# A change to a kernel

A Trainium2 kernel in raw Bass. Each change is traced through the code before it is run; then its result is given, and at the end why.

## The inputs

The reference program's inputs, by name, type and shape:

~~~text
L0_attn_x: float32 [4, 1024, 256]
L0_attn_Wq: float32 [256, 256]
L0_attn_Wk: float32 [256, 256]
L0_attn_Wv: float32 [256, 256]
L0_attn_Wf1: float32 [256, 32]
L0_attn_Wf2: float32 [32, 256]
L0_attn_Wbeta: float32 [256, 8]
L0_attn_Wog1: float32 [256, 32]
L0_attn_Wog2: float32 [32, 256]
L0_attn_norm_w: float32 [256]
L0_attn_Wo: float32 [256, 256]
L0_ffn_w1: float32 [8, 1024, 256]
L0_ffn_w2: float32 [8, 256, 512]
L0_ffn_router_w: float32 [8, 256]
~~~

## The kernel

This version passes the check below. Parts that the changes do not touch are left out, as marked.

~~~python
import numpy as np
from contextlib import ExitStack
from dataclasses import dataclass
import concourse.bass as bass
from concourse import mybir
F32 = mybir.dt.float32
I32 = mybir.dt.int32
U32 = mybir.dt.uint32
ALU = mybir.AluOpType
ACT = mybir.ActivationFunctionType
AX = mybir.AxisListType
P = 128
BATCH, SEQ, DIM = 4, 1024, 256
TOKENS = BATCH * SEQ
KCH = DIM // P
EXPERTS, INNER, TOPK = 8, 512, 2
# ... lines 17 to 19 left out
SLOTS = TOKENS * TOPK // P + EXPERTS - 1
# ... lines 21 to 30 left out
GROUPS = 4
GT = TOKENS // P // GROUPS
LEAD, CHOSEN = 2, GROUPS - 1
HEADS, HD = 8, 32
HQ = P // HD
CHAINS = (HEADS // HQ) * BATCH
RANK = 32
# ... lines 38 to 41 left out
PT = CT * UN
# ... lines 43 to 46 left out
LOW, PAIR = 3, 2
# ... lines 48 to 52 left out
FG = 2 * RANK + HEADS
# ... lines 54 to 116 left out
class Routing(Counting):
    def __init__(self, table, lasting, sb, sem, banks, rw, ident, rows, slot_u):
        super().__init__(lasting, sem("r_own"))
        self.rw, self.ident, self.lower = rw, ident, lasting["lower"]
# ... lines 121 to 124 left out
        self.prob, self.rank, self.both, self.slot, self.pick = (
            sb(n, [P, GT, EXPERTS]) for n in ("prob", "rank", "both", "slot", "pick"))
# ... lines 127 to 131 left out
        (self.s_stat, self.s_var, self.s_ln, self.s_std, self.s_xn, self.s_tr, self.s_xt, self.s_gate, self.s_sub, self.s_exp,
         self.s_both, self.s_cnt, self.s_rows) = (
            sem("r_" + n) for n in "stat var ln std xn tr xt gate sub exp both cnt rows".split())
# ... lines 135 to 191 left out
    def rank_vector(self, dve, g):
# ... lines 193 to 205 left out
        dve.tensor_scalar(r.both[:, :, :], r.rank[:, :, :], float(TOPK), None, ALU.is_lt).then_inc(r.s_both, 1)
# ... lines 207 to 235 left out
        before = r.p_c[g][0].rearrange("p (i e) -> p i e", e=EXPERTS)
# ... lines 237 to 252 left out
    def std_scalar(self, act, g):
# ... lines 254 to 256 left out
        act.activation(self.rstd[:, :], self.rstd[:, :], ACT.Exp, scale=-0.5).then_inc(self.s_std, 1)
# ... lines 258 to 273 left out
    def gate_tensor(self, pe, g, counts=None):
        r, b = self, g % len(self.rows)
        def gate(i):
            n = GT * g + i
            pe.wait_ge(r.s_xt, n + 1)
            if i == 0 and g > 1:
                pe.wait_ge(r.s_sub, g - 1)
            for k in range(KCH):
                t = pe.matmul(r.p_g[g][:, i * EXPERTS:(i + 1) * EXPERTS], r.xt[n % 2][:, k, :], r.rw[:, k, :], start=(k == 0), stop=(k == KCH - 1))
            t.then_inc(r.s_gate, 1)
        for i in range(GT):
# ... lines 285 to 288 left out
            for k in range(KCH):
                t = pe.transpose(r.p_t[n % 2][:, k * P:(k + 1) * P], r.rows[b][:, i, k * P:(k + 1) * P], r.ident[:, :])
            t.then_inc(r.s_tr, 1)
            if i > 0:
                gate(i - 1)
            if i == GT // 2 and counts is not None:
                r.count_tensor(pe, counts)
        gate(GT - 1)
    def late_turn_tensor(self, pe, g, q):
# ... lines 298 to 300 left out
        for i in range(2):
            for k in range(KCH):
                t = pe.transpose(r.late[:, i * DIM + k * P:i * DIM + (k + 1) * P], r.rows[b][:, 2 * q + i, k * P:(k + 1) * P], r.ident[:, :])
# ... lines 304 to 310 left out
    def late_gate_tensor(self, pe, g, q):
        r, n = self, GT * g + 2 * q
        pe.wait_ge(r.s_xt, n + 2)
        for i in range(2):
            for k in range(KCH):
                t = pe.matmul(r.p_g[g][:, (2 * q + i) * EXPERTS:(2 * q + i + 1) * EXPERTS], r.xt[i][:, k, :], r.rw[:, k, :], start=(k == 0), stop=(k == KCH - 1))
            t.then_inc(r.s_gate, 1)
    def count_tensor(self, pe, g):
# ... lines 319 to 322 left out
        flat = r.both[:, :, :].rearrange("p i e -> p (i e)")
# ... lines 324 to 329 left out
class Table:
    def __init__(self, sb, sem, groups):
        self.full = (groups * (TOKENS // GROUPS) * TOPK - EXPERTS * (P - 1)) // (2 * P) * 2
# ... lines 333 to 389 left out
    def rest_entries_vector(self, dve, r):
# ... lines 391 to 395 left out
        rest = t.tile_f[0:1, t.full:SLOTS]
        link(dve.tensor_scalar(rest, rest, t.used[0:1, 0:1], float(t.full), ALU.add, ALU.subtract))
        dve.tensor_copy(t.tile[:, t.full:SLOTS], rest).then_inc(t.s_tab, 1)
# ... lines 399 to 404 left out
def spare_rows(eng, empty, xs, s):
    for m in range(SPARE_TILES):
        eng.dma_start(xs[XS_SPARE + m * P:XS_SPARE + (m + 1) * P, :], empty[:, :]).then_inc(s, 16)
def ffn_first(nc, tag, x_in, x1, a, xs, pool_sems):
    with ExitStack() as ctx:
# ... lines 410 to 415 left out
        psum = [ctx.enter_context(nc.psum_tensor(f"{tag}_bank{i}", [P, 512], F32)) for i in range(8)]
        consts, lasting = constants(sb, SHARED)
        ident, rw = lasting["ident"], sb("rw", [P, KCH, EXPERTS])
# ... lines 419 to 421 left out
        s_x = [sem(f"x{g}") for g in range(GROUPS)]
        x = [sb(f"x{i}", [P, GT, DIM]) for i in range(GROUPS)]
# ... lines 424 to 427 left out
        r = Routing(table, lasting, sb, sem, (psum[0:2], p_g, p_c), rw, ident, [sb(f"rows{i}", [P, GT, XW]) for i in range(GROUPS)],
                    [sb(f"slot_u{i}", [P, TOPK, GT], U32) for i in range(GROUPS)])
        def first_sync(sp):
            for g in range(GROUPS):
                for b in range(BATCH):
                    sp.dma_start(x[g][:, 2 * b:2 * b + 2, :], x_in[b * SEQ + g * PT:b * SEQ + (g + 1) * PT, :].rearrange("(i p) d -> p i d", p=P)).then_inc(s_x[g], 16)
# ... lines 434 to 436 left out
            for g in range(GROUPS):
                sp.wait_ge(s_x[g], 16 * BATCH)
                for b in range(BATCH):
# ... lines 440 to 443 left out
            sp.wait_ge(s_copy, 16 * BATCH * LEAD)
# ... lines 445 to 448 left out
        def first_vector(dve):
            for g in range(CHOSEN + 1):
                dve.wait_ge(s_x[g], 16 * BATCH)
# ... lines 452 to 480 left out
        def first_gpsimd(pool):
# ... lines 482 to 486 left out
            pool.wait_ge(s_copy, 16 * BATCH * GROUPS)
# ... lines 488 to 490 left out
        late = Late(r, CHOSEN, x[CHOSEN], s_x[CHOSEN], s_cst, 16 * 2, s_init, SPARE_TILES, empty, 16 * TOPK * GT * LEAD,
                    [LEAD, CHOSEN], Slots(None, None, 0, 1, 6, 8, 9, 13))
        experts(nc, sb, sem, psum, a, ident, table, wts, xs, x1, pool_sems, first, late, ahead)
        clear(nc, sems)
def ffn_second(nc, tag, a, table, x2, out, xs, pool_sems):
    with ExitStack() as ctx:
# ... lines 497 to 502 left out
        psum = [ctx.enter_context(nc.psum_tensor(f"{tag}_bank{i}", [P, 512], F32)) for i in range(8)]
        consts, lasting = constants(sb, SHARED)
        ident, rw, s_copy = lasting["ident"], sb("rw", [P, KCH, EXPERTS]), sem("copy")
        s_cst, s_x, s_init = sem("cst"), sem("x"), sem("init")
        x, empty = sb("x", [P, GT, DIM]), sb("empty", [P, XW])
        table.room(sb, sem)
        r = Routing(table, lasting, sb, sem, (psum[0:2], [late_gate(psum)], [late_counts(psum)]), rw, ident,
# ... lines 510 to 514 left out
        def next_sync(sp, load):
# ... lines 516 to 518 left out
            for b in range(BATCH):
                sp.dma_start(x[:, 2 * b:2 * b + 2, :], token_rows(x2, b * SEQ + CHOSEN * PT, PT // P)).then_inc(s_x, 16)
# ... lines 521 to 525 left out
        def first_gpsimd(pool):
            pool.wait_ge(s_cst, 16 * 2)
            table.empty(pool, empty, lasting["part"][:, 0:1])
            pool.wait_ge(s_x, 16 * BATCH)
        def copy_out(sp):
            for g in range(GROUPS):
                rows = slice(g * TOKENS // GROUPS, (g + 1) * TOKENS // GROUPS)
                sp.dma_start(out[rows, :].rearrange("(p i) d -> p (i d)", p=P),
                             x2[rows, :].rearrange("(p i) d -> p (i d)", p=P)).then_inc(s_copy, 16)
            sp.wait_ge(s_copy, 16 * GROUPS)
        wts = Weights(sb, sem)
        first = Front(first_sync, next_sync, None, first_scalar, first_tensor, first_gpsimd)
        late = Late(r, 0, x, s_x, s_cst, 16 * 2, s_init, 0, empty, 16 * TOPK * GT * PASSES,
                    [0], Slots(2, 4, 6, 7, 12, 14, 15, 19))
        ahead = [sb(f"ahead{i}", [P, XW])[:, :] for i in range(AHEAD)]
        experts(nc, sb, sem, psum, a, ident, table, wts, xs, x2, pool_sems, first, late, ahead, copy_out)
# ... lines 542 to 555 left out
class Late:
# ... lines 557 to 559 left out
    s_x: object
# ... lines 561 to 578 left out
class Weights:
    def __init__(self, sb, sem):
        self.w1, self.w2 = sb("w1", [P, EXPERTS * KCH * 2 * INNER]), sb("w2", [P, EXPERTS * ICH * DIM])
        self.s = sem("w")
    def load(self, sp, a, which):
        for e in which:
            if e > 0:
                sp.wait_ge(self.s, 32 * e)
            sp.dma_start(self.w1[:, e * 2048:(e + 1) * 2048].rearrange("p (k f) -> p k f", k=KCH), a["w1t"][e]).then_inc(self.s, 16)
# ... lines 588 to 590 left out
def experts(nc, sb, sem, psum, a, ident, table, wts, xs, total, pool_sems, first_of, late, rows_ahead, finish=None):
    rows = [sb(f"tile{i}", [P, XW]) for i in range(2)]
    ahead = len(rows_ahead)
    rowsT = [sb(f"tileT{i}", [P, KCH * P]) for i in range(2)]
# ... lines 595 to 600 left out
    half_now = [[sb(f"{n}{i}", [P, KCH, INNER]) for i in range(2)] for n in ("gate_now", "up_now")]
# ... lines 602 to 607 left out
    s_xT, s_xTs, s_first, s_place, s_wt = sem("xT"), sem("xTs"), sem("first"), sem("place"), sem("wt")
# ... lines 609 to 615 left out
    def arrived(eng, m, j, b):
        if early(m, ahead - 2):
            eng.wait_ge(s_ahead[m], 16)
        else:
            eng.wait_ge(s_in[b], 16 * j + (16 - 8 * ahead))
    def fetch(eng, copy, m, b, half):
        e = eng.value_load(table.expert[0:1, bass.ds(m, 1)], min_val=0, max_val=EXPERTS - 1)
        eng.wait_ge(wts.s, e * 32 + 32)
        src = w1[:, :].rearrange("p (e k s f) -> p e k s f", e=EXPERTS, k=KCH, s=2)[:, bass.ds(e, 1), :, half, :]
        copy(half_now[half][b][:, :, :], src.rearrange("p e k f -> p (e k) f")).then_inc(s_now[half], 1)
    with nc.Block() as block:
        @block.sync
        def _(sp):
# ... lines 629 to 639 left out
            if first_of.next_sync is not None:
# ... lines 641 to 654 left out
            if finish is not None:
# ... lines 656 to 659 left out
        def _(pe):
            def turn_rows(m, j, b):
# ... lines 662 to 664 left out
                for k in range(KCH):
                    t = pe.transpose(p_x[:, k * P:(k + 1) * P], tile(m, b)[:, k * P:(k + 1) * P], ident[:, :])
                t.then_inc(s_xT, 1)
            def up(m, b, half):
# ... lines 669 to 673 left out
                bank = (p_g if half == 0 else p_u)[b]
                for i in range(ICH):
                    for k in range(KCH):
                        t = pe.matmul(bank[:, i * P:(i + 1) * P],
                                      half_now[half][b][:, k, i * P:(i + 1) * P],
                                      rowsT[b][:, k * P:(k + 1) * P], start=(k == 0), stop=(k == KCH - 1))
# ... lines 680 to 725 left out
        def _(act):
            def route(m):
                if at.moments is not None and m == at.moments + 1:
# ... lines 729 to 737 left out
            def step(m, b, last=False):
# ... lines 739 to 747 left out
                act.activation(inner[b][:, :], p_g[b][:, :], ACT.Silu).then_inc(s_silu, 1)
# ... lines 749 to 764 left out
        def _(dve):
# ... lines 766 to 793 left out
            def route(m):
                if m == at.stats:
                    dve.wait_ge(late.s_x, 16 * BATCH)
                    dve.wait_ge(late.s_cst, late.constants)
                if at.stats is not None and at.stats <= m < at.stats + 2:
# ... lines 799 to 824 left out
            if first_of.vector is not None:
# ... lines 826 to 839 left out
        def _(pool):
            def step(m, j, b):
# ... lines 842 to 845 left out
                pool.indirect_dma_start(total, bass.IndirectOffsetOnAxis(ap=place[b][:, 0:1], axis=0), yout[b][:, :], None,
# ... lines 847 to 866 left out
def attn_constants():
# ... lines 868 to 870 left out
    for g in range(2):
        sel[g * HQ + p // HD, g, p] = -1.0
# ... lines 873 to 875 left out
class Setup:
# ... lines 877 to 879 left out
    vector_end: object
# ... lines 881 to 883 left out
def attn(nc, x1, x2, xs, w, f_scr, table, pool_sems):
    cst = w
    with ExitStack() as ctx:
# ... lines 887 to 889 left out
        psum = [ctx.enter_context(nc.psum_tensor(f"at_bank{i}", [P, 512], F32)) for i in range(2)]
# ... lines 891 to 893 left out
        wq, wk, wv, wo = (last(n, [P, KCH, DIM]) for n in ("wq", "wk", "wv", "wo"))
        nw, rw = last("nw", [P, KCH]), last("rw", [P, KCH, EXPERTS])
        wcat = last("wcat", [P, KCH, FG])
        wrank = last("wrank", [P, DIM])
        consts, lasting = constants(last, sum(CONSTS.values()))
        ident, headsum, headcol = (lasting[n] for n in ("ident", "headsum", "headcol"))
# ... lines 900 to 908 left out
        fg = last("fg", [FG, BATCH * PT])
        kept_rows, kept_slots = last("kept_rows", [P, GT, XW]), last("kept_slots", [P, TOPK, GT], U32)
        xT = gt[:, :, :].rearrange("p (k c) t -> p k (c t)", k=KCH)
        S = last("S", [P, CHAINS, HD])
# ... lines 913 to 915 left out
        s_w, s_const, s_init, s_stat, *s_x = kept
        begin = ctx.enter_context(ExitStack())
        first_rows = {n: begin.enter_context(nc.sbuf_tensor(f"begin_{n}", [P, BATCH * PT // P, DIM], F32)) for n in ("xa", "ya")}
        first_rows["stats"] = begin.enter_context(nc.sbuf_tensor("begin_stats", [P, BATCH * PT // P, 6], F32))
        loads = 16 * 10
        def setup_sync(sp):
            for b in range(BATCH):
                sp.dma_start(first_rows["xa"][:, 2 * b:2 * b + 2, :], token_rows(x1, b * SEQ, PT // P)).then_inc(s_x[b // 2], 16)
            sp.dma_start(consts[:, :], cst["consts"]).then_inc(s_const, 16)
            for dst, src in ((wcat, "wcat"), (wk, "wk"), (rw, "rwt")):
                sp.dma_start(dst[:, :, :], w[src]).then_inc(s_w, 16)
            sp.dma_start(nw[:, :], w["nw"]).then_inc(s_w, 16)
            sp.wait_ge(s_w, loads)
        def setup_scalar(act):
# ... lines 930 to 935 stand in the diff
        def setup_vector(dve):
            dve.memset(epsk[:, :], EPS)
            dve.memset(eps4[:, :], 4 * EPS)
            dve.memset(mask[:, :], 1.0).then_inc(s_init, 1)
            dve.wait_ge(s_init, 1)
            dve.memset(mask[:, :].rearrange("p (u s) -> p u s", s=GS)[:, :, 0:1], 0.0)
            dve.memset(S[:, :, :], 0.0)
            xa, stats = first_rows["xa"], first_rows["stats"]
            for h in range(2):
                dve.wait_ge(s_x[h], 16 * BATCH // 2)
                for i in range(h * BATCH * PT // P // 2, (h + 1) * BATCH * PT // P // 2):
                    dve.bn_stats(stats[:, i, :], xa[:, i, :]).then_inc(s_stat, 1)
            dve.wait_ge(s_stat, BATCH * PT // P)
        def setup_vector_end(dve):
# ... lines 950 to 955 left out
            for c in range(KCH):
                dve.tensor_scalar(wo[:, c, :], wo[:, c, :], nw[:, c:c + 1], None, ALU.mult)
            Routing.start(dve, table, lasting)
        setup = Setup(setup_sync, setup_scalar, setup_vector, setup_vector_end, s_const, s_w, loads)
# ... lines 960 to 968 left out
        def routing(sb, sem, banks):
            return Routing(table, lasting, sb, sem, banks, rw, ident, [kept_rows], [kept_slots])
# ... lines 971 to 974 left out
        def rows(sb, z, b, begins):
            b["o"], b["xr"] = sb("o", [P, CHAINS, PT], at=z), sb("xr", [P, BATCH * PT // P, DIM], at=z)
            if begins:
                b["xa"], b["ya"] = (sb(n, [P, BATCH * PT // P, DIM], at=z) for n in ("xa", "ya"))
                b["stats"] = sb("stats", [P, BATCH * PT // P, 6], at=z)
        def one(tag, s, nxt):
            scope, sb, sem, sems = emission(tag)
            with scope:
                b = fetched(sem)
                decays_and_triangles(nc, sb, sem, psum, s, env, nxt is None)
                with ExitStack() as z:
                    rows(sb, z, b, nxt is not None)
# ... lines 987 to 990 left out
        with scope:
            between(nc, sb, sem, psum, None, 0, env, {"o": None, "xr": None, **first_rows}, routing, setup)
# ... lines 993 to 998 left out
QUARTERS = [(g, c) for g in range(2) for c in range(2)]
BY_TIME = [(g, c) for c in range(2) for g in range(2)]
def both(t, g, c):
    return t[:, g * BATCH + 2 * c:g * BATCH + 2 * c + 2, :].rearrange("p c t -> p (c t)")
def between(nc, sb, sem, psum, prev, nxt, env, z, routing, setup=None):
    (x2, xs, wq, wk, wo, wcat, wrank, ident, headsum, epsk, eps4, k, q, kb, gt, xT, fg, lf, table, pool_sems) = (
        env[n] for n in ("x2 xs wq wk wo wcat wrank ident headsum epsk eps4 k q kb gt xT fg lf table pool_sems").split())
    o, xr, xa, ya, stats = (z[n] for n in ("o", "xr", "xa", "ya", "stats"))
    ends, begins = prev is not None, nxt is not None
    routes = ends and begins
    NT = BATCH * PT // P
# ... lines 1010 to 1013 left out
    with ExitStack() as scope:
# ... lines 1015 to 1021 left out
        s_fg, s_fgc, s_bt, s_beta = sem("fg"), sem("fgc"), sem("bt"), sem("beta")
        s_mm, s_ev, s_lv, s_rv = sem("mm"), sem("ev"), sem("lv"), sem("rv")
# ... lines 1024 to 1030 left out
        with nc.Block() as block:
            @block.sync
            def _(sp):
                stores = 0
                if setup is not None:
                    setup.sync(sp)
                if ends:
                    for b in range(BATCH):
# ... lines 1039 to 1044 left out
            def _(pool):
                if ends:
                    for j, (g, c) in enumerate(BY_TIME):
                        pool.wait_ge(s_y, j + 1)
                        pool.tensor_tensor(sqy[j][:, :], both(o, g, c), both(o, g, c), ALU.mult).then_inc(s_sqy, 1)
                if begins:
                    for j, (g, c) in enumerate(QUARTERS):
                        pool.wait_ge(s_ev, j + 1)
                        pool.tensor_tensor(sqk[j][:, :], both(k, g, c), both(k, g, c), ALU.mult).then_inc(s_sq, 1)
            @block.tensor
            def _(pe):
                def job(j):
                    t, w, g, c = JOBS[j]
                    if j >= 3:
                        pe.wait_ge(s_ev, j - 2)
                    for kc in range(KCH):
                        i = pe.matmul(psum[j % 3][:, :], w[:, kc, g * P:(g + 1) * P], xT[:, kc, c * 512:(c + 1) * 512],
                                      start=(kc == 0), stop=(kc == KCH - 1))
                    i.then_inc(s_mm, 1)
                if setup is not None:
                    pe.wait_ge(setup.s_const, 16)
                for first in (0, 2):
# ... lines 1067 to 1069 left out
                    for i in range(2 * first, 2 * first + 4) if begins else ():
# ... lines 1071 to 1073 left out
                        for c in range(KCH):
                            t = pe.transpose(psum[i % 2][:, c * P:(c + 1) * P], xn[:, i, c * P:(c + 1) * P], ident[:, :])
                        t.then_inc(s_tr, 1)
                if begins:
                    if setup is not None:
                        pe.wait_ge(setup.s_w, setup.loads)
                    for c in range(2):
                        pe.wait_ge(s_xt, NT // 2 * (c + 1))
                        for kc in range(KCH):
                            t = pe.matmul(psum[2 + c][0:FG, :], wcat[:, kc, :], xT[:, kc, c * 512:(c + 1) * 512],
                                          start=(kc == 0), stop=(kc == KCH - 1))
                        t.then_inc(s_fg, 1)
                if ends:
                    for i in range(NT):
# ... lines 1088 to 1092 left out
                        for g in range(2):
                            t = pe.matmul(psum[i % 2][:, 0:DIM], o[:, g * BATCH + b, half * P:(half + 1) * P], wo[:, g, :], start=(g == 0), stop=(g == 1))
                        t.then_inc(s_wo, 1)
                if begins:
                    pe.wait_ge(s_fgc, 2)
                    for j, (g, c) in enumerate(QUARTERS):
                        if ends:
                            pe.wait_ge(s_ly, j + 1)
                        pe.matmul(psum[4 + j][:, :], wrank[0:RANK, g * P:(g + 1) * P], fg[0:RANK, c * 512:(c + 1) * 512],
# ... lines 1102 to 1109 left out
                if begins:
                    for j in range(4, 8):
                        job(j)
                    for j in range(4):
                        pe.wait_ge(s_sq, j + 1)
                        pe.wait_ge(s_ev, min(j + 5, 8))
# ... lines 1116 to 1119 left out
                    for j, (g, c) in enumerate(QUARTERS):
                        pe.wait_ge(s_lf, j + 1)
                        pe.matmul(psum[4 + j][:, :], wrank[2 * RANK:FG, g * P:(g + 1) * P], fg[2 * RANK:FG, c * 512:(c + 1) * 512],
                                  start=True, stop=True).then_inc(s_bb, 1)
            @block.scalar
            def _(act):
                def job(j):
                    t, w, g, c = JOBS[j]
                    act.wait_ge(s_mm, j + 1)
                    act.activation(both(t, g, c), psum[j % 3][:, :], ACT.Silu).then_inc(s_ev, 1)
                def turn(i):
                    act.wait_ge(s_tr, i + 1)
                    act.copy(xT[:, :, i * P:(i + 1) * P], psum[i % 2][:, 0:DIM].rearrange("p (k t) -> p k t", k=KCH)).then_inc(s_xt, 1)
                act.preload_act_table_set("natural_log_exp_and_others")
                if setup is not None:
                    setup.scalar(act)
                if begins:
# ... lines 1137 to 1139 left out
                    act.activation(rstd[:, :], rstd[:, :], ACT.Exp, scale=-0.5).then_inc(s_std, 1)
                def spread(j):
                    act.wait_ge(s_ssy, j + 1)
                    act.activation(ry[j][:, :], psum[4 + j][:, :], ACT.Ln, bias=eps4[:, 0:1], scale=1.0 / HD).then_inc(s_ly, 1)
                def inverse_root(j):
                    act.wait_ge(s_ly, j + 1)
                    act.activation(ry[j][:, :], ry[j][:, :], ACT.Exp, scale=-0.5).then_inc(s_ry, 1)
                def decayed(j):
                    act.wait_ge(s_a, j + 1)
                    act.activation(lg[j][:, :], lg[j][:, :], ACT.Exp, scale=-1.0).then_inc(s_e, 1)
# ... lines 1150 to 1152 left out
                for first in (0, 2):
                    if ends and (first == 0 or not begins):
                        spread(first)
                        spread(first + 1)
# ... lines 1157 to 1160 left out
                    if ends and first == 2 and begins:
                        spread(2)
                        spread(3)
# ... lines 1164 to 1166 left out
                if begins:
                    for c in range(2):
                        act.wait_ge(s_fg, c + 1)
                        act.copy(fg[:, c * 512:(c + 1) * 512], psum[2 + c][0:FG, :]).then_inc(s_fgc, 1)
# ... lines 1171 to 1178 left out
                elif begins:
# ... lines 1180 to 1183 left out
                if begins:
# ... lines 1185 to 1188 left out
                    act.activation(fg[2 * RANK:FG, :], fg[2 * RANK:FG, :], ACT.Tanh, scale=0.5).then_inc(s_bt, 1)
# ... lines 1190 to 1192 left out
                    for first in (0, 2):
# ... lines 1194 to 1197 left out
                        for j in two:
                            act.wait_ge(s_n1, j + 1)
                            act.activation(rn[j][:, :], rn[j][:, :], ACT.Exp, scale=-0.5).then_inc(s_n2, 1)
            @block.vector
            def _(dve):
# ... lines 1203 to 1207 left out
                def log_f(j):
                    g, c = QUARTERS[j]
                    dve.wait_ge(s_l, j + 1)
                    dve.scalar_tensor_tensor(
                        out=lf[:, g * BATCH + 2 * c:g * BATCH + 2 * c + 2, :].rearrange("p c (u s) -> p (c u) s", s=GS)[:, :, 1:GS],
                        in0=psum[4 + j][:, :].rearrange("p (u t) -> p u t", t=CT), scalar=0.0,
                        in1=lg[j][:, :].rearrange("p (u t) -> p u t", t=CT), op0=ALU.min, op1=ALU.subtract).then_inc(s_lf, 1)
                if setup is not None:
                    setup.vector(dve)
# ... lines 1217 to 1226 left out
                for first in (0, 2):
                    if ends:
                        for g, c in BY_TIME[first:first + 2]:
                            dve.scalar_tensor_tensor(out=both(o, g, c), in0=both(gt, g, c), scalar=1.0, in1=both(o, g, c), op0=ALU.add, op1=ALU.mult).then_inc(s_y, 1)
# ... lines 1231 to 1237 left out
                if ends:
                    for j, (g, c) in enumerate(BY_TIME):
                        dve.wait_ge(s_ry, j + 1)
                        dve.tensor_tensor(both(o, g, c), both(o, g, c), ry[j][:, :], ALU.mult).then_inc(s_yn, 1)
                    for i in range(NT + 1):
                        if i < NT:
                            dve.wait_ge(s_wo, i + 1)
                            dve.tensor_tensor(xr[:, i, :], xr[:, i, :], psum[i % 2][:, 0:DIM], ALU.add).then_inc(s_out, 1)
                        if i > 0 and routes:
                            dve.wait_ge(s_out, i)
                            r.stats_vector(dve, xr, i - 1)
                if routes:
                    r.moments_vector(dve, 0)
                    r.norm_vector(dve, 0, xr)
                    for j in range(3):
                        log_f(j)
# ... lines 1254 to 1259 stand in the diff
                    dve.wait_ge(s_bt, 1)
                    dve.tensor_scalar(fg[2 * RANK:FG, :], fg[2 * RANK:FG, :], 1.0, None, ALU.add).then_inc(s_beta, 1)
                    for j, (g, c) in enumerate(QUARTERS):
                        dve.wait_ge(s_n2, j + 1)
                        dve.tensor_tensor(both(k, g, c), both(k, g, c), rn[j][:, :], ALU.mult).then_inc(s_kn, 1)
# ... lines 1265 to 1272 stand in the diff
    HALVES = CHAINS // 2
    with ExitStack() as outer:
        a_sb = sb("a_sb", [P, CHAINS * UN, PAIR * RW], at=outer)
        a_top = sb("a_top", [P, CHAINS * UN, RW], at=outer)
        s_tk, s_tst = sem("tk"), [sem(f"tst{i}") for i in range(2)]
        fsum = [sb(f"fsum{i}", [P, UN // 4 * FE], at=outer) for i in range(2)]
        tk = sb("tk", [P, HQ, FE], at=outer)
        def chain(n):
            return n // 2 + HALVES * (n % 2)
        def regroup(sp, n):
# ... lines 1283 to 1285 left out
        with ExitStack() as scope:
# ... lines 1287 to 1327 left out
            with nc.Block() as block:
                @block.vector
                def _(dve):
# ... lines 1331 to 1342 left out
                    def differences(n):
# ... lines 1344 to 1347 left out
                        for l, T in enumerate(LEVELS[:LOW]):
# ... lines 1349 to 1387 left out
                def _(pool):
                    def two(t, c):
                        return t[:, c, :].rearrange("p (n r) -> p n r", r=2)
                    for n in range(CHAINS):
# ... lines 1392 to 1395 left out
                        both = qb[:, :, c, :].rearrange("p a (n r) -> p n a r", r=2)
# ... lines 1397 to 1408 left out
                        pool.tensor_tensor(out[:, :, 0:4].rearrange("p n (a r) -> p n a r", r=2), kf2.unsqueeze(2).to_broadcast([P, NB, 2, 2]), both, ALU.mult)
# ... lines 1410 to 1418 left out
                def _(act):
# ... lines 1420 to 1435 left out
                    def exps(n):
# ... lines 1437 to 1440 left out
                        for l in (1, 2, 0):
                            T = LEVELS[l]
                            act.activation(level(E, l)[:, :, 0:T], level(d[b], l)[:, :, 0:T], ACT.Exp, scale=-1.0)
# ... lines 1444 to 1486 left out
                def _(pe):
                    def tiles(bank, u0, lo, hi):
                        for uu in range(UN // 2):
                            for h in range(HQ):
                                r = slice(HD * h, HD * h + HD)
                                t = pe.matmul(bank[r, uu * 2 * RW:(uu + 1) * 2 * RW],
# ... lines 1493 to 1517 left out
                def _(sp):
                    for n in range(CHAINS):
# ... lines 1520 to 1522 left out
                        for x in range(4):
                            sp.dma_start(f_scr[chain(n), :, x * UN // 4 * FE:(x + 1) * UN // 4 * FE],
                                         fsum[n % 2][x * HD:x * HD + HQ, :]).then_inc(s_tst[n % 2], 16)
# ... lines 1526 to 1529 left out
def invert(nc, scope, sb, sem, psum, s, env, a_sb, a_top, tk, s_tk):
    ident, ta, mask, xT, fg, wv, wrank, v, gt = (env[n] for n in "ident ta mask xT fg wv wrank v gt".split())
    def tb(name, shape):
        return sb(name, shape, at=scope)
    ng, tm = tb("ng", [P, HQ * HS]), tb("tm", [P, HQ * HS])
    aq = tb("aq", [P, CT, HQ, SUB])
    zz, pr = tb("zz", [P, HQ * CT * CT]), tb("pr", [P, 3, HQ * CT * CT])
    s_zero, s_one, s_tp, s_ev, s_fine = sem("zero"), sem("one"), sem("tp"), sem("gev"), sem("fine")
    s_diag, s_aq, s_tc, s_bk, s_bke = sem("diag"), sem("aq"), sem("tc"), sem("bk"), sem("bke")
    s_inv, s_val, s_vale, s_acc = sem("inv"), sem("val"), sem("vale"), sem("acc")
    VALUES = [(t, g, c) for t in (v, gt) for g, c in QUARTERS]
    KEYS, GROUPS = 4 * LOW, 6 * LOW
    SIZES = (2, 4, 8, 16)
    SMALL = sum(2 * (2 * m - 1) for m in SIZES[:-1])
    TERMS = (0, 1, 2, 3, 5, 7, 9, 11, 15, 13)
    FORMED = (1, 2, 3, 7, 10, 13, 16, 19, 21, 22)
    PRODUCT, PARTS = FORMED[-1], len(TERMS)
    ring = [pr[:, i, :] for i in range(3)] + [zz[:, :]] + [
        a_top[:, :, :].rearrange("p g x -> p (g x)")[:, i * HQ * CT * CT:(i + 1) * HQ * CT * CT] for i in range(3)]
    def term(x):
        return ring[x % len(ring)].rearrange("p (b j i) -> p b j i", b=HQ, j=CT)
# ... lines 1551 to 1557 stand in the diff
    tc = a_sb[:, :, :].rearrange("p g c -> p (g c)")[:, 0:SUB * HQ * SUB].rearrange("p (j h i) -> p j h i", j=SUB, h=HQ)
    def place(n):
        return (LOW - 1 - n // 4, n % 4) if n < KEYS else (LOW - 1 - (n - KEYS) // 2, 4 + n % 2)
    def column(n, cc):
        level, x = place(n)[0], 4 * place(n)[1] + cc
        return a_sb[:, :, (level - 1) * RW + x] if level > 0 else a_top[:, :, x]
    def runs(n):
        level, gq = place(n)
        T = LEVELS[level]
        out = []
        per = 2 * T if gq < 4 else T
        base = 4 * (gq if gq < 4 else gq - 4)
        cc = 0
        while cc < 4:
            m, xx = (base + cc) // per, (base + cc) % per
            cnt = min(4 - cc, per - xx)
            row0 = 4 * T * m + 2 * T + xx if gq < 4 else 2 * T * m + T + xx
            out.append((cc, cnt, gq >= 4, row0, 4 * T * m, 2 * T * m, 2 * T))
            cc += cnt
        return out
    def sums(first, inner):
        return bass.AP(tensor=tk, offset=first, ap=[[HQ * FE, P]] + inner)
    def inverse(eng):
        n = [0]
        def step(ins):
            n[0] += 1
            ins.then_inc(s_inv, 1)
            if n[0] > 1:
                eng.wait_ge(s_inv, n[0] - 1)
        for size, m in enumerate(SIZES[:-1]):
            if size == 0:
                eng.wait_ge(s_fine, 1)
            else:
                eng.wait_ge(s_ev, 4 * size)
            blocks = HQ * SUB // (2 * m)
            def blk(t, j0, nj, i0, ni, dj=SUB, di=1):
                return bass.AP(tensor=t, offset=j0 * SUB + i0,
                               ap=[[HQ * HS, P], [2 * m * (SUB + 1), blocks], [dj, nj], [di, ni]])
# ... lines 1596 to 1607 left out
            def step_wait():
                eng.wait_ge(s_inv, n[0])
            def zmult(x):
                kk = m - 1 - x
                dst = z if x == 0 else pv[x % 3]
                return eng.tensor_tensor(dst[:, :, :, 0:kk + 1], blk(ng, m, m, kk, kk + 1, di=0), blk(tm, kk, m, 0, kk + 1, dj=0), ALU.mult)
            def zadd(x):
                kk = m - 1 - x
                return eng.tensor_tensor(z[:, :, :, 0:kk + 1], z[:, :, :, 0:kk + 1], pv[x % 3][:, :, :, 0:kk + 1], ALU.add)
            def xmult(kk):
                rows = m - kk
                out = blk(tm, m, m, 0, m) if kk == 0 else pv[kk % 3][:, :, 0:rows, :]
                return eng.tensor_tensor(out, blk(tm, m + kk, rows, m + kk, m, di=0), z[:, :, kk:kk + 1, :].to_broadcast([P, blocks, rows, m]), ALU.mult)
            def xadd(kk):
                rows = m - kk
                out = blk(tm, m + kk, rows, 0, m)
                return eng.tensor_tensor(out, out, pv[kk % 3][:, :, 0:rows, :], ALU.add)
# ... lines 1625 to 1627 left out
        def blk(t, j0, nj, i0, ni, dj=SUB, di=1):
            return bass.AP(tensor=t, offset=j0 * SUB + i0, ap=[[HQ * HS, P], [SUB * (SUB + 1), HQ], [dj, nj], [di, ni]])
        def zterm(x):
            kk = CT - 1 - x
            return eng.tensor_tensor(term(x)[:, :, :, 0:kk + 1], blk(ng, CT, CT, kk, kk + 1, di=0), blk(tm, kk, CT, 0, kk + 1, dj=0), ALU.mult)
        def xterm(x):
            rows = CT - x
            return eng.tensor_tensor(term(x)[:, :, 0:rows, :], blk(tm, CT + x, rows, CT + x, CT, di=0), z_sum[:, :, x:x + 1, :].to_broadcast([P, HQ, rows, CT]), ALU.mult)
        def zpair(x):
            a, b = term(x)[:, :, :, 0:CT - 1 - x], term(x + 1)[:, :, :, 0:CT - 1 - x]
            return eng.tensor_tensor(a, a, b, ALU.add)
# ... lines 1639 to 1649 stand in the diff
                    eng.wait_ge(s_acc, PARTS * p + x // 2 - 1)
                step(one(x))
                if x in (5, 7, 9, 11, 13):
                    step(two(x - 2))
            step(two(CT - 3))
        assert n[0] == SMALL + 2 * PRODUCT
# ... lines 1656 to 1661 stand in the diff
        def _(pe):
            for n in range(GROUPS):
                if n >= 8:
                    pe.wait_ge(s_ev, n - 7)
                for cc in range(4):
# ... lines 1667 to 1673 stand in the diff
                    t = pe.transpose(back_bank(n)[:, cc * P:(cc + 1) * P], src.rearrange("p h i -> p (h i)"), ident[:, :])
                t.then_inc(s_bk, 1)
            def total(p, y):
                x = TERMS[y]
                pe.wait_ge(s_inv, SMALL + PRODUCT * p + FORMED[y])
                if p == 0:
                    for half in range(2):
                        heads = slice(half * HQ // 2, (half + 1) * HQ // 2)
                        t = pe.matmul(z_sum[:, heads, :, 0:CT - x], ident[:, :], term(x)[:, heads, :, 0:CT - x],
                                      start=(y == 0), stop=(y == PARTS - 1), skip_group_check=True)
                else:
                    H = CT // 2
                    if x < H:
                        pe.matmul(x_sum[0][:, :, x:H, :], ident[:, :], term(x)[:, :, 0:H - x, :],
                                  start=(y == 0), stop=(x == H - 1), skip_group_check=True)
                    first = max(x, H)
# ... lines 1690 to 1727 stand in the diff
        @block.scalar
        def _(act):
            def zeros(shape):
                return bass.AP(tensor=mask, offset=0, ap=[[UN * GS, P]] + [[0, n] for n in shape])
            def rest():
                for m in (1,) + SIZES:
                    blocks = HQ * SUB // (2 * m)
                    dst = bass.AP(tensor=tm, offset=m, ap=[[HQ * HS, P], [2 * m * (SUB + 1), blocks], [SUB, m], [1, m]])
                    act.copy(dst, zeros((blocks, m, m))).then_inc(s_zero, 1)
                act.copy(aq[:, :, :, :], zeros((CT, HQ, SUB))).then_inc(s_zero, 1)
                act.wait_ge(s_zero, len(SIZES) + 2)
                act.wait_ge(s_tk, 16 * CHAINS)
                for x in range(2):
                    dst = bass.AP(tensor=aq, offset=x, ap=[[HQ * CT * SUB, P], [SUB, HQ], [2 * (HQ * SUB + 2), CT // 2], [HQ * SUB + 2, 2]])
                    act.copy(dst, sums(2 + 2 * x, [[FE, HQ], [12, CT // 2], [1, 2]])).then_inc(s_aq, 1)
                dst = bass.AP(tensor=aq, offset=HQ * SUB, ap=[[HQ * CT * SUB, P], [SUB, HQ], [2 * HQ * SUB + 4, CT // 2], [1, 2]])
                act.copy(dst, sums(10, [[FE, HQ], [12, CT // 2], [1, 2]])).then_inc(s_aq, 1)
            for n in range(GROUPS):
                if n == KEYS:
                    rest()
                act.wait_ge(s_tp, n + 1)
                level = place(n)[0]
                bank = psum[n % 8][:, :].rearrange("p (c h l i) -> p h c l i", c=4, h=HQ, l=2)
                parts = [(slice(0, P), level - 1)] if level > 0 else [(slice(0, P // 2), 0), (slice(P // 2, P), 1)]
                for cc, cnt, isq, row0, i0, l0, width in runs(n):
                    for part, l in parts:
                        src = bank[part, :, cc:cc + cnt, l, l0:l0 + width]
                        dst = (aq[:, :, :, :].rearrange("p t h i -> p h t i") if isq else ngv)[part, :, row0:row0 + cnt, i0:i0 + width]
                        i = act.copy(dst, src)
                i.then_inc(s_ev, 1)
            def compact(rows, cols, src=None):
                src = tmv[:, :, rows, cols] if src is None else src
                act.copy(tc[:, rows, :, cols], src.rearrange("p h j i -> p j h i")).then_inc(s_tc, 1)
            def back(n):
                act.wait_ge(s_bk, n + 1)
# ... lines 1763 to 1789 stand in the diff
            dve.memset(tm[:, :].rearrange("p (h j s) -> p h j s", h=HQ, s=SUB + 1)[:, :, :, 0:1], 1.0).then_inc(s_one, 1)
            dve.wait_ge(s_tk, 16 * CHAINS)
            dst = bass.AP(tensor=tm, offset=SUB, ap=[[HQ * HS, P], [4 * (SUB + 1), HQ * CT // 2], [2 * (SUB + 1), 2]])
            dve.tensor_copy(dst, sums(0, [[12, HQ * CT // 2], [1, 2]])).then_inc(s_diag, 1)
            dst = bass.AP(tensor=ng, offset=2 * SUB, ap=[[HQ * HS, P], [4 * (SUB + 1), HQ * CT // 2], [SUB, 2], [1, 2]])
            dve.tensor_copy(dst, sums(6, [[12, HQ * CT // 2], [2, 2], [1, 2]])).then_inc(s_fine, 1)
            dve.wait_ge(s_one, 1)
            dve.wait_ge(s_diag, 1)
            inverse(dve)
def scan(nc, sb, sem, psum, s, env, z, nxt):
    k, q, kb, v, eg, ek, ta, S = (env[n] for n in "k q kb v eg ek ta S".split())
    o, xa, stats, s_pre, s_nxt = (z[n] for n in ("o", "xa", "stats", "pre", "nxt"))
    NT = BATCH * PT // P
# ... lines 1803 to 1805 left out
    with ExitStack() as scope:
# ... lines 1807 to 1823 left out
        with nc.Block() as block:
            @block.sync
            def _(sp):
                if nxt is not None:
                    for b in range(BATCH):
                        sp.dma_start(xa[:, 2 * b:2 * b + 2, :], pass_rows(env["x1"], nxt, b)).then_inc(s_nxt, 16)
                for b in range(BATCH):
                    sp.wait_ge(s_S[1], 2 * b + 5)
                    sp.dma_start(z["xr"][:, 2 * b:2 * b + 2, :], pass_rows(env["x1"], s, b)).then_inc(s_pre, 16)
                sp.wait_ge(s_pre, 16 * BATCH)
# ... lines 1834 to 1859 left out
            def _(pe):
                def step(u, b):
                    def tiles(product):
                        for c in range(HC):
                            for h in range(HQ):
# ... lines 1865 to 1925 left out
            def _(dve):
# ... lines 1927 to 1929 left out
                def step(u, b, last, row=None):
# ... lines 1931 to 1943 left out
                    if row is not None:
# ... lines 1945 to 1962 left out
                if nxt is not None:
                    dve.wait_ge(s_nxt, 16 * BATCH)
                with dve.Fori(STAT // 2, (STAT + NT) // 2) as j:
                    for b in range(2):
                        step(2 * j + b, b, False, 2 * j + b - STAT if nxt is not None else None)
                step(UN - 2, 0, False)
                step(UN - 1, 1, True)
                if nxt is not None:
# ... lines 1971 to 1973 left out
def macaron(nc, a, x, out):
    def scratch(name, shape):
        return nc.dram_tensor(name, shape, F32, kind="Internal").ap()
    with ExitStack() as ctx:
# ... lines 1978 to 1984 left out
        attn(nc, x1, x2, xs, a, scratch("f", [CHAINS, HQ, UN * FE]), table, pool_sems[1])
        ffn_second(nc, "ffn2", a, table, x2, out, xs, pool_sems[1])
def layouts(i):
    def chunks(w):
        return w.reshape(KCH, P, -1).transpose(1, 0, 2)
    w = {n: i["L0_attn_" + n] for n in "Wq Wk Wv Wf1 Wf2 Wbeta Wog1 Wog2 norm_w Wo".split()}
    return {
        "x": i["L0_attn_x"].reshape(TOKENS, DIM),
        "wq": chunks(w["Wq"]), "wk": chunks(w["Wk"]), "wv": chunks(w["Wv"]), "wo": chunks(w["Wo"]),
        "wcat": chunks(np.concatenate([w["Wf1"], w["Wog1"], w["Wbeta"]], 1)),
        "wf2": w["Wf2"], "wog2": w["Wog2"], "nw": w["norm_w"].reshape(KCH, P).T,
        "w1t": i["L0_ffn_w1"].transpose(0, 2, 1).reshape(EXPERTS, KCH, P, 2 * INNER).transpose(0, 2, 1, 3),
        "w2t": i["L0_ffn_w2"].transpose(0, 2, 1).reshape(EXPERTS, ICH, P, DIM).transpose(0, 2, 1, 3),
        "rwt": i["L0_ffn_router_w"].T.reshape(KCH, P, EXPERTS).transpose(1, 0, 2),
        **ffn_constants(), **attn_constants(),
    }
def kernel(**inputs):
# ... lines 2002 to 2012 left out
    return r.results[0]["out_0_dram"].reshape(BATCH, SEQ, DIM)
~~~

## The check

Each version is built for the chip and then run in the instruction-level simulator with its race detector on. The run must end, and the outputs must be finite and agree with the reference within bounds. A version can fail by a data race, a semaphore race, a deadlock, NaN or inf, wrong values, a read of memory that it has not written, or a refusal by the build. The simulator fills memory that was never written with NaN and refuses most reads of bytes that still belong to an earlier tile.

## Change 1, to the kernel above

~~~diff
--- before.py
+++ after.py
@@ -930,6 +930,8 @@
             act.dma_start(wrank[0:RANK, :], w["wf2"]).then_inc(s_w, 16)
             act.dma_start(wrank[RANK:2 * RANK, :], w["wog2"]).then_inc(s_w, 16)
             act.dma_start(wrank[2 * RANK:FG, :], cst["negsel"]).then_inc(s_w, 16)
+            for h in range(2):
+                act.wait_ge(s_x[h], 16 * BATCH // 2)
             for dst, src in ((wq, "wq"), (wv, "wv"), (wo, "wo")):
                 act.dma_start(dst[:, :, :], w[src]).then_inc(s_w, 16)
             act.wait_ge(s_init, 1)
@@ -1254,6 +1256,8 @@
                     r.logits_vector(dve, 0)
                     r.choose_vector(dve, 0, lambda: log_f(3))
                 elif begins:
+                    if setup is not None:
+                        setup.vector_end(dve)
                     for j in range(4):
                         log_f(j)
                 if begins:
@@ -1265,8 +1269,6 @@
                         dve.wait_ge(s_kn, j + 1)
                         dve.wait_ge(s_bb, j + 1)
                         dve.tensor_tensor(both(kb, g, c), both(k, g, c), psum[4 + j][:, :], ALU.mult).then_inc(s_kb, 1)
-                if setup is not None:
-                    setup.vector_end(dve)
 def decays_and_triangles(nc, sb, sem, psum, s, env, last=False):
     (k, kf, kfk, q, kb, qb, lf, eg, ek, mask, headcol, f_scr) = (
         env[n] for n in "k kf kfk q kb qb lf eg ek mask headcol f_scr".split())
@@ -1551,7 +1553,7 @@
     z_sum = env["wide"][:, :].rearrange("p (b j i) -> p b j i", b=HQ, j=CT)
     x_sum = [psum[i][:, :].rearrange("p (b j i) -> p b j i", b=HQ, j=CT // 2) for i in range(2)]
     def back_bank(n):
-        return psum[n] if n < 8 else psum[4 + n % 4]
+        return psum[4 + n % 4]
     def square(t):
         return t[:, :].rearrange("p (h x) -> p h x", h=HQ)[:, :, 0:SUB * SUB].rearrange("p h (j i) -> p h j i", i=SUB)
     ngv, tmv = square(ng), square(tm)
@@ -1639,11 +1641,12 @@
         def xpair(x):
             a, b = term(x)[:, :, 1:CT - x, :], term(x + 1)[:, :, 0:CT - 1 - x, :]
             return eng.tensor_tensor(a, a, b, ALU.add)
-        eng.wait_ge(s_ev, GROUPS)
         for p, one, two in ((0, zterm, zpair), (1, xterm, xpair)):
             if p > 0:
                 eng.wait_ge(s_acc, PARTS)
             for x in range(CT):
+                if (p, x) == (0, 4):
+                    eng.wait_ge(s_ev, GROUPS)
                 if 7 <= x <= 10:
                     eng.wait_ge(s_acc, PARTS * p + x - 6)
                 elif x in (12, 14):
@@ -1656,6 +1659,7 @@
     with nc.Block() as block:
         @block.gpsimd
         def _(pool):
+            pool.wait_ge(s_ev, GROUPS)
             scatter(pool, env["kept_rows"], env["kept_slots"], env["xs"], env["pool_sems"]["scat"])
             pool.wait_ge(env["pool_sems"]["scat"], (s + 1) * (16 * TOPK * GT))
         @block.tensor
@@ -1667,7 +1671,9 @@
                     t = pe.transpose(psum[n % 8][:, cc * P:(cc + 1) * P], column(n, cc), ident[:, :])
                 t.then_inc(s_tp, 1)
             def back(n):
-                if n >= 8:
+                if n < 4:
+                    pe.wait_ge(s_vale, 5 + n)
+                else:
                     pe.wait_ge(s_bke, n - 3)
                 for cc in range(4):
                     src = aq[:, 4 * n + cc, :, :] if n < 4 else tc[:, 4 * (n - 4) + cc, :, :]
@@ -1690,38 +1696,32 @@
                     t = pe.matmul(x_sum[1][:, :, first - H:H, :], ident[:, :], term(x)[:, :, first - x:CT - x, :],
                                   start=(y == 0), stop=(y == PARTS - 1), skip_group_check=True)
                 t.then_inc(s_acc, 1)
-            pe.wait_ge(s_ev, GROUPS)
-            pe.wait_ge(s_aq, 3)
-            for n in range(4):
-                back(n)
             for j, (t, g, c) in enumerate(VALUES):
+                bank = psum[4 + j % 4]
                 if j < 4:
-                    pe.wait_ge(s_bke, j + 1)
+                    pe.wait_ge(s_ev, 5 + j)
                     for kc in range(KCH):
-                        t = pe.matmul(psum[j][:, :], wv[:, kc, g * P:(g + 1) * P], xT[:, kc, c * 512:(c + 1) * 512],
+                        t = pe.matmul(bank[:, :], wv[:, kc, g * P:(g + 1) * P], xT[:, kc, c * 512:(c + 1) * 512],
                                       start=(kc == 0), stop=(kc == KCH - 1))
                 else:
                     pe.wait_ge(s_vale, j - 3)
-                    t = pe.matmul(psum[j % 4][:, :], wrank[RANK:2 * RANK, g * P:(g + 1) * P], fg[RANK:2 * RANK, c * 512:(c + 1) * 512], start=True, stop=True)
+                    t = pe.matmul(bank[:, :], wrank[RANK:2 * RANK, g * P:(g + 1) * P], fg[RANK:2 * RANK, c * 512:(c + 1) * 512], start=True, stop=True)
                 t.then_inc(s_val, 1)
-            pe.wait_ge(s_vale, len(VALUES))
-            for p in range(2):
-                for y in range(PARTS):
-                    total(p, y)
-                    if (p, y) == (0, 3):
-                        pe.wait_ge(s_tc, 2)
-                        back(4)
-                    elif (p, y) == (0, 5):
-                        back(5)
-                    elif (p, y) == (1, 2):
-                        back(6)
-                    elif (p, y) == (1, 4):
-                        back(7)
-                    elif (p, y) == (1, 6):
-                        pe.wait_ge(s_tc, 3)
-                        back(8)
-                    elif (p, y) == (1, 7):
-                        back(9)
+            pe.wait_ge(s_ev, GROUPS)
+            pe.wait_ge(s_aq, 3)
+            for y in range(PARTS):
+                total(0, y)
+                if 1 <= y <= 4:
+                    back(y - 1)
+                if y == 5:
+                    pe.wait_ge(s_tc, 2)
+                if 5 <= y <= 8:
+                    back(y - 1)
+            for y in range(PARTS):
+                total(1, y)
+            pe.wait_ge(s_tc, 3)
+            back(8)
+            back(9)
             pe.wait_ge(s_tc, 4)
             back(10)
             back(11)
@@ -1763,27 +1763,23 @@
                 col = SUB + 4 * n if n < 4 else 4 * (n - 4)
                 act.copy(ta[:, :, :, col:col + 4].rearrange("p u c j -> p c u j"),
                          back_bank(n)[:, :].rearrange("p (j c u) -> p c u j", j=4, c=CHAINS)).then_inc(s_bke, 1)
-            for n in range(4):
-                back(n)
             act.preload_act_table_set("silu_and_others")
             for j, (t, g, c) in enumerate(VALUES):
                 act.wait_ge(s_val, j + 1)
                 if j < 4:
-                    act.activation(both(t, g, c), psum[j][:, :], ACT.Silu).then_inc(s_vale, 1)
+                    act.activation(both(t, g, c), psum[4 + j][:, :], ACT.Silu).then_inc(s_vale, 1)
                 else:
-                    act.activation(both(t, g, c), psum[j % 4][:, :], ACT.Tanh, scale=0.5).then_inc(s_vale, 1)
+                    act.activation(both(t, g, c), psum[j][:, :], ACT.Tanh, scale=0.5).then_inc(s_vale, 1)
             act.wait_ge(s_inv, SMALL)
             compact(slice(0, CT), slice(0, SUB))
             compact(slice(CT, SUB), slice(CT, SUB))
-            for n in range(4, 8):
+            for n in range(8):
                 back(n)
             act.wait_ge(s_acc, PARTS + TERMS.index(CT // 2 - 1) + 1)
             compact(slice(CT, CT + CT // 2), slice(0, CT), x_sum[0])
-            for n in range(8, 10):
-                back(n)
             act.wait_ge(s_acc, 2 * PARTS)
             compact(slice(CT + CT // 2, SUB), slice(0, CT), x_sum[1])
-            for n in range(10, 12):
+            for n in range(8, 12):
                 back(n)
         @block.vector
         def _(dve):
~~~

### Trace

1. The diff, hunk by hunk.
 - `setup_scalar`: two waits on `s_x[h]` before the `wq`, `wv`, `wo` loads.
 - `between`, vector: `setup.vector_end(dve)` moves from the end to before the four `log_f`.
 - `back_bank`: always `psum[4 + n % 4]`.
 - `inverse`: `eng.wait_ge(s_ev, GROUPS)` moves from before p = 0 to (p, x) = (0, 4).
 - gpsimd: a wait on `s_ev` before `scatter`.
 - PE `back`: n < 4 waits `s_vale` 5 + n; the others wait `s_bke` n - 3.
 - PE main: values go first, in banks 4 to 7, behind `s_ev` 5 + j; then `s_ev` GROUPS and `s_aq`; totals and backs are re-interleaved.
 - ScalarE: values read banks 4 to 7; the backs come after the two compacts, and 8 to 11 after both `x_sum` compacts.

2. `setup_scalar`. The sync queue issues four loads with `.then_inc(s_x[b // 2], 16)`, so each `s_x[h]` ends at 32, and the wait is `16 * BATCH // 2` = 32. Those loads precede sync's own `sp.wait_ge(s_w, loads)`. Can a cycle form? Sync waits for 160, which is ten loads: four from sync (`wcat`, `wk`, `rw`, `nw`) and six from ScalarE. ScalarE's new wait needs only loads already issued. No cycle; it closes on the four `sp.dma_start(first_rows["xa"]...` lines.

3. `vector_end`. The call runs with `prev` None, so `routes` is false and `elif begins` is taken once. It multiplies `wo` by `nw` in place. Is the arrival of `wo` still ordered before that? Formerly the call stood behind `log_f`, `s_bt` and `s_n2`, all downstream of PE's `pe.wait_ge(setup.s_w, setup.loads)`. At the new place only a wait inside `vector_end` itself could do it, and its first six lines are left out. No finding is drawn from it. `wo` is read by PE only under `if ends`, so no reader is disturbed.

4. Bank geometry. `x_sum` views a 512-column bank as HQ × CT × CT/2 = 4 × 16 × 8, so CT = 16. `z_sum` has 4 × 16 × 16 = 1024 fp32, two banks. Which physical banks `wide` holds is in lines left out. Backs and values now use only psum[4..7].

5. The transposes on PE. `GROUPS = 6 * LOW` = 18 and `KEYS` = 12. The loop is `for n in range(GROUPS)`, with `if n >= 8: pe.wait_ge(s_ev, n - 7)`, then four transposes into `psum[n % 8]` and `t.then_inc(s_tp, 1)`.
 - n = 0 to 7 fill banks 0 to 7 with no wait.
 - n = 8 waits `s_ev` 1 and refills bank 0.
 - n = 12 waits `s_ev` 5 and refills bank 4; n = 13, 14, 15 refill banks 5, 6, 7 behind 6, 7, 8.
 - n = 17 waits `s_ev` 10 and refills bank 1.
 So banks 4 to 7 are each used twice: by groups 4 + j and by groups 12 + j.

6. ScalarE's side of the same loop: `act.wait_ge(s_tp, n + 1)`, copies out of `psum[n % 8]`, then `i.then_inc(s_ev, 1)`. Group n is evacuated when `s_ev` reaches n + 1. Group 12 + j is therefore out of bank 4 + j at `s_ev` = 13 + j. Before group 12, ScalarE runs `rest()`, which holds `act.wait_ge(s_tk, 16 * CHAINS)` and several copies, so group 12 is read late.

7. The value matmuls. The new lines are `bank = psum[4 + j % 4]` and, for j < 4, `pe.wait_ge(s_ev, 5 + j)`. Does 5 + j protect bank 4 + j?
 - On reaching j = 0 PE has already passed the group 17 wait, so `s_ev` is at least 10. The wait for 5 passes at once.
 - Bank 4 then holds group 12, whose copy gives `s_ev` 13. The matmul with `start=(kc == 0)` overwrites bank 4.
 - j = 1 waits 6, needs 14; j = 2 waits 7, needs 15; j = 3 waits 8, needs 16.
 All four waits are short by eight; they cover the first use of the bank, not the second.

8. Could another line order the group 12 copy before the j = 0 matmul? Between the transposes and the values PE only has definitions. `pe.wait_ge(s_ev, GROUPS)` and `pe.wait_ge(s_aq, 3)` now stand after the value loop. The largest earlier count is 10, from n = 17. PE's own order puts its write after its transposes, but says nothing of ScalarE's read. Nothing orders them. The Trainium skill's PSUM page says a TensorE write and a ScalarE read in one bank and quadrant at once raise a collision, with no arbitration. The old code met `s_ev` GROUPS first. This suspicion becomes a finding: a race in banks 4 to 7.

9. Effect on data: group 12 + j belongs to `n >= KEYS`, so its copies go to `aq`. If the matmul lands first, `aq` takes value products. That would be wrong values as well, but behind the unordered access.

10. `inverse`. For sizes 2, 4, 8 the waits are `s_fine`, `s_ev` 4 and `s_ev` 8. `zterm(0)` reads `blk(ng, CT, CT, ...)`, in the 16 × 16 block below the diagonal. `place` gives level 0 to groups 8 to 11, and their copies go to `ngv`. With the wait moved to (0, 4), is `s_ev` 12 held before x = 0? The printed waits stop at 8; lines 1625 to 1627 are left out. The run of sizes suggests these groups are the ones read, so a second race is likely but not settled. The ring itself closes: terms 0 to 3 use `pr` and `zz`, and `a_top` pieces begin at x = 4, where `s_ev` GROUPS stands.

11. Later order. PE back(0) waits `s_vale` 5, and ScalarE reads bank 4's j = 4 value before that increment: bank 4 + n is free. Back(4) waits `s_bke` 1. `s_tc` 2 comes from the first compacts, which wait `s_inv` SMALL, with no need of PE totals. Backs 8 and 9 follow `s_tc` 3, given after the p = 1 total of TERMS index 4. Backs 10 and 11 wait `s_tc` 4 after all totals. No cycle appears. ScalarE's write of `gt` at j = 4 waits `s_val` 5, after all four `xT` reads, since matmuls complete in order.

12. The Pool wait on `s_ev` 18 is met by ScalarE alone and only delays `scatter`.

13. Ranking. Most certain is step 7: PE writes psum[4 + j] behind `s_ev` 5 + j while ScalarE's read of group 12 + j, counted at 13 + j, is unordered, on every schedule. The possible race on `ng` is of the same kind. The forecast is a data race report in the PSUM banks, ahead of any comparison of values.

Verdict before the run: it fails with a data race (chance of passing: 3 in 100).

### Result

The version failed with a data race.

~~~text
PsumBankConflict: PSUM bank conflict (core 0): Activation READ(at_bank4) and the earlier PE WRITE(at_bank4) both use PSUM bank 4, partitions 0-31, and nothing orders them: the earlier instruction is PE instruction #2620 and engine Activation is only synchronized with PE instructions through #2598.
Prior Instruction I-5528 :  PE Matmult out=[dt.float32@at_bank4_set:[[512, 128], [1, 512]]] in=[dt.float32@at_gt_set+1024:[[2048, 128], [1, 512]], dt.float32@at_wv_set+256:[[512, 128], [1, 128]]] start_tensor_calc=False stop_tensor_calc=True tile_size=(128, 128) tile_position=(0, 0)  update:S[pass_val]++1
Current Instruction I-5709 : ACT TensorCopy wait:S[pass_tp]>=13 out=[dt.float32@pass_aq_set+256:[[2048, 128], [32, 4], [128, 2], [1, 4]]] in=[dt.float32@at_bank4_set+16:[[512, 128], [32, 4], [128, 2], [1, 4]]] 
~~~

## Trying a fix

Step 7: the PE write, 5528, is the j = 0 value matmul; the Activation read, 5709, waiting `pass_tp` 13, is group 12's copy from `at_bank4`. The waits need 13 + j. Step 10's likely slip, `zterm(0)` before groups 8 to 11 arrive, needs `KEYS`.

~~~diff
--- before.py
+++ after.py
@@ -1642,4 +1642,5 @@
             a, b = term(x)[:, :, 1:CT - x, :], term(x + 1)[:, :, 0:CT - 1 - x, :]
             return eng.tensor_tensor(a, a, b, ALU.add)
+        eng.wait_ge(s_ev, KEYS)
         for p, one, two in ((0, zterm, zpair), (1, xterm, xpair)):
             if p > 0:
@@ -1700,5 +1701,5 @@
                 bank = psum[4 + j % 4]
                 if j < 4:
-                    pe.wait_ge(s_ev, 5 + j)
+                    pe.wait_ge(s_ev, 13 + j)
                     for kc in range(KCH):
                         t = pe.matmul(bank[:, :], wv[:, kc, g * P:(g + 1) * P], xT[:, kc, c * 512:(c + 1) * 512],
~~~

Counts 13 to 16 follow the copies of groups 12 to 15, so banks 4 to 7 are empty before each value matmul. ScalarE reaches 18 on the transposes alone, before it waits for a value, so neither new wait closes a cycle. `KEYS` puts level 0's copies before `zterm(0)`, while `GROUPS` still guards the `a_top` pieces at x = 4. The remaining risk is a later race in left-out lines. Chance of passing: 88 in 100.

The patched version passed the check.

The run confirms the patch as a whole, though not on a chip. Counts 13 to 16 cure the bank race and give up the overlap of the first values with `rest()` and the copy of group 12; each count frees only the bank of its own value, not all four. The `KEYS` wait, untested alone, guesses at left-out lines and may be redundant. The forecast's "on the transposes alone" is false: `rest()` also has `act.wait_ge(s_tk, 16 * CHAINS)`. No cycle follows. Groups 16 and 17 are of level 0 too, but their copies go to `aq`, so `KEYS` covers only level 0's copies to `ng`.

## Why change 1 failed

A refill of a PSUM bank has to wait for the copy of the last tile put there; the transpose loop's `psum[n % 8]` fixes which tile that is. Before the change, `pe.wait_ge(s_ev, GROUPS)` ahead of the values covered every group. On a chip the matmul can overwrite scores not yet copied to `aq`, and simultaneous PE and ScalarE access can collide, as step 8 says. No chip run is shown.

The trace in hindsight. The forecast was right, by the real cause. Steps 5 to 8 decided it.

Step 11 is false in "the p = 1 total of TERMS index 4": `CT // 2 - 1` is 7, and 7 stands at index 5 of `TERMS`, so the wait is `s_acc` 16. Its finding of no cycle is untouched. Step 4 gives the view of `x_sum` in the wrong order: `j=CT // 2` makes it 4 × 8 × 16, and CT is still 16.

Step 10 left open whether `s_ev` 12 is held before `zterm(0)`, because of left-out lines. The patched version adds that wait together with the other mend, and no run had the bank mend without it, so the question stays open. Step 3 also rested on left-out lines. The patched version keeps `vector_end` at its new place and passes, but which line orders the arrival of `wo` is still not shown.

To carry over. When a change moves matmuls ahead of a full-count wait, check that a wait still ahead of each refill counts the copy of the last tile put in that bank, not of an earlier one that shared it.
